# A change to a kernel

A Trainium2 kernel in Tile. Each change is traced through the code before it is run; then its result is given, and at the end why.

## The reference

~~~python
import numpy as np
import jax
import jax.numpy as jnp
def _softmax(x, axis=-1):
    return jax.nn.softmax(x, axis=axis)
def _gelu(x):
    return jax.nn.gelu(x, approximate=True)
def _silu(x):
    return jax.nn.silu(x)
def _sigmoid(x):
    return jax.nn.sigmoid(x)
def _layernorm(x, axis=-1, eps=1e-05):
    m = jnp.mean(x, axis=axis, keepdims=True)
    v = jnp.var(x, axis=axis, keepdims=True)
    return (x - m) / jnp.sqrt(v + eps)
def _scatter_add(tgt, idx, src, axis=0):
    return tgt.at[idx].add(src)
def _segment_sum(src, seg, n):
    return jax.ops.segment_sum(src, seg, n)
kernel_name = 'mk_adaln_d1_jaxref_r4_52f4b9'
def setup_inputs(seed: int=0):
    np.random.seed(seed)
    _w = jnp.asarray
    def _L0_attn_setup():
        import jax, jax.numpy as jnp
        import numpy as np
        EPS = 1e-15
        HEAD_DIM = 32
        PAD_VAL = 1.0
        key = jax.random.key(seed)
        k1, k2, k3, k4 = jax.random.split(key, 4)
        B, N, C = (2, 1024, 512)
        s = 1.0 / np.sqrt(C).astype(np.float32)
        x = jax.random.normal(k1, (B, N, C), jnp.float32)
        w_qkv = jax.random.normal(k2, (3 * C, C), jnp.float32) * s
        w_proj = jax.random.normal(k3, (C, C), jnp.float32) * s
        b_proj = jax.random.normal(k4, (C,), jnp.float32) * 0.01
        return {'x': x, 'w_qkv': w_qkv, 'w_proj': w_proj, 'b_proj': b_proj}
    _L0_attn_in = _L0_attn_setup()
    def _L0_ffn_setup():
        import jax, jax.numpy as jnp
        import numpy as np
        TOP_K = 2
        key = jax.random.key(seed)
        ks = jax.random.split(key, 4)
        G, S, F, E, H = (4, 512, 512, 8, 512)
        return {'x': jax.random.normal(ks[0], (G, S, F), dtype=jnp.float32), 'router_logits': jax.random.normal(ks[1], (F, E), dtype=jnp.float32) * 0.02, 'gating_einsum': jax.random.normal(ks[2], (E, 2, H, F), dtype=jnp.float32) * 0.02, 'linear': jax.random.normal(ks[3], (E, H, F), dtype=jnp.float32) * 0.02, 'per_expert_scale': jnp.ones((E,), dtype=jnp.float32), 'router_scale': jnp.ones((F,), dtype=jnp.float32)}
    _L0_ffn_in = _L0_ffn_setup()
    _L0_c = _w((lambda *s: np.random.randn(*s).astype(np.float32) * 0.05)(2, 512))
    _L0_wmod = _w((lambda *s: np.random.randn(*s).astype(np.float32) * 0.05)(512, 6 * 512) * 512 ** (-0.5))
    _d = {'L0_attn_x': _L0_attn_in['x'], 'L0_attn_w_qkv': _L0_attn_in['w_qkv'], 'L0_attn_w_proj': _L0_attn_in['w_proj'], 'L0_attn_b_proj': _L0_attn_in['b_proj'], 'L0_ffn_router_logits': _L0_ffn_in['router_logits'], 'L0_ffn_gating_einsum': _L0_ffn_in['gating_einsum'], 'L0_ffn_linear': _L0_ffn_in['linear'], 'L0_ffn_per_expert_scale': _L0_ffn_in['per_expert_scale'], 'L0_ffn_router_scale': _L0_ffn_in['router_scale'], 'L0_c': _L0_c, 'L0_wmod': _L0_wmod}
    _x0 = _d['L0_attn_x']
    _d['L0_attn_x'] = jax.random.normal(jax.random.fold_in(jax.random.key(seed), 1), (2, 4096, 512), dtype=_x0.dtype)
    del _x0
    return _d
def reference(L0_attn_x, L0_attn_w_qkv, L0_attn_w_proj, L0_attn_b_proj, L0_ffn_router_logits, L0_ffn_gating_einsum, L0_ffn_linear, L0_ffn_per_expert_scale, L0_ffn_router_scale, L0_c, L0_wmod):
    def _L0_attn_ref(x, w_qkv, w_proj, b_proj):
        import jax, jax.numpy as jnp
        import numpy as np
        EPS = 1e-15
        HEAD_DIM = 32
        PAD_VAL = 1.0
        B, N, C = x.shape
        d = HEAD_DIM
        h = C // d
        qkv = (x @ w_qkv.T).reshape(B, N, 3, C)
        q, k, v = (qkv[:, :, 0], qkv[:, :, 1], qkv[:, :, 2])
        def to_heads(t):
            return t.reshape(B, N, h, d).transpose(0, 2, 3, 1)
        q = jax.nn.relu(to_heads(q))
        k = jax.nn.relu(to_heads(k))
        v = to_heads(v)
        v_pad = jnp.pad(v, ((0, 0), (0, 0), (0, 1), (0, 0)), constant_values=PAD_VAL)
        vk = jnp.einsum('bhen,bhdn->bhed', v_pad, k)
        out = jnp.einsum('bhed,bhdn->bhen', vk, q)
        out = out[:, :, :-1] / (out[:, :, -1:] + EPS)
        out = out.reshape(B, C, N).transpose(0, 2, 1)
        return out @ w_proj.T + b_proj
    def _L0_ffn_ref(x, router_logits, gating_einsum, linear, per_expert_scale, router_scale):
        import jax, jax.numpy as jnp
        import numpy as np
        TOP_K = 2
        G, S, F = x.shape
        E = router_logits.shape[-1]
        H = linear.shape[1]
        k = TOP_K
        dtype = x.dtype
        var = jnp.mean(jnp.square(x.astype(jnp.float32)), axis=-1, keepdims=True)
        router_input = x * jax.lax.rsqrt(var + 1e-06).astype(dtype)
        root_size = jax.lax.rsqrt(jnp.array(F, dtype=dtype))
        router_input = router_input * root_size * router_scale.astype(dtype)
        logits = jnp.einsum('gsd,de->gse', router_input, router_logits.astype(dtype))
        logits32 = logits.astype(jnp.float32)
        probs = jax.nn.softmax(logits32, axis=-1)
        _, choices = jax.lax.approx_max_k(logits32, k=k)
        indicator = jax.nn.one_hot(choices, E, dtype=probs.dtype).sum(axis=-2)
        renorm = jnp.sum(indicator * probs, axis=-1, keepdims=True)
        renorm = jnp.where(renorm > 0.0, renorm, 1.0)
        weights = probs / renorm
        x_flat = x.reshape((-1, F))
        batch_size = G * S
        choices_flat = choices.ravel()
        xs_order = choices_flat.argsort()
        xs_reverse_argsort = xs_order.argsort()
        xs_indices = jnp.repeat(jnp.arange(batch_size), k)[xs_order]
        sorted_xs = x_flat[xs_indices, :]
        choices_oh = jax.nn.one_hot(choices, num_classes=E, dtype=jnp.int32)
        tokens_per_expert = jnp.sum(choices_oh, axis=(0, 1, 2))
        combine_weights = (choices_oh.astype(jnp.float32) * jnp.expand_dims(weights, axis=2)).sum(axis=-1).astype(weights.dtype)
        w_gate = jnp.transpose(gating_einsum, (0, 3, 1, 2)).reshape(E, F, 2 * H)
        gate_out = jax.lax.ragged_dot(sorted_xs, w_gate.astype(dtype), group_sizes=tokens_per_expert)
        gate_out = gate_out.reshape(gate_out.shape[0], 2, H)
        activation = jax.nn.gelu(gate_out[:, 0, :]) * gate_out[:, 1, :]
        expert_outputs = jax.lax.ragged_dot(activation, linear.astype(dtype), group_sizes=tokens_per_expert)
        expert_indices = jnp.repeat(jnp.arange(E), tokens_per_expert, total_repeat_length=expert_outputs.shape[0])
        expert_outputs = expert_outputs * per_expert_scale.astype(expert_outputs.dtype)[expert_indices, None]
        out = expert_outputs[xs_reverse_argsort].reshape((G, S, k, -1))
        out = jnp.einsum('blkd,blk->bld', out, combine_weights, preferred_element_type=out.dtype)
        return out
    x = L0_attn_x
    mod = (_silu(L0_c) @ L0_wmod).reshape(L0_c.shape[0], 6, 1, -1)
    sa, ca, ga, sb, cb, gb = (mod[:, 0], mod[:, 1], mod[:, 2], mod[:, 3], mod[:, 4], mod[:, 5])
    ga = (2 * (ga >= 0) - 1) * jnp.maximum(jnp.abs(ga), 0.25)
    gb = (2 * (gb >= 0) - 1) * jnp.maximum(jnp.abs(gb), 0.25)
    h = _layernorm(x, axis=-1) * (1 + ca) + sa
    x = x + ga * _L0_attn_ref(h, L0_attn_w_qkv, L0_attn_w_proj, L0_attn_b_proj)
    h = _layernorm(x, axis=-1) * (1 + cb) + sb
    x = x + gb * _L0_ffn_ref(h, L0_ffn_router_logits, L0_ffn_gating_einsum, L0_ffn_linear, L0_ffn_per_expert_scale, L0_ffn_router_scale)
    return x
_drawn_inputs = setup_inputs
def setup_inputs(seed=0):
    import zlib
    import numpy as np
    out = dict(_drawn_inputs(seed))
    spreads = {'L0_ffn_per_expert_scale': (1.0, 0.6), 'L0_ffn_router_scale': (1.0, 0.6)}
    factors = {'L0_attn_w_qkv': 8.0,
     'L0_attn_w_proj': 7.993,
     'L0_attn_b_proj': 8.0,
     'L0_ffn_router_logits': 6.807,
     'L0_ffn_gating_einsum': 5.853,
     'L0_ffn_linear': 5.858,
     'L0_c': 4.628,
     'L0_wmod': 4.646}
    for name, (base, spread) in spreads.items():
        noise = np.random.default_rng([zlib.crc32(name.encode()), seed]).standard_normal(out[name].shape)
        drawn = base * np.exp(spread * noise) if base else spread * noise
        out[name] = jnp.asarray(drawn.astype(out[name].dtype))
    for name, factor in factors.items():
        out[name] = (out[name] * factor).astype(out[name].dtype)
    return out
~~~

## The kernel

This version passes the check below. Parts that the changes do not touch are left out, as marked.

~~~python
from contextlib import ExitStack
import concourse.bass as bass
import concourse.tile as tile
from concourse import mybir
from concourse.bass import IndirectOffsetOnAxis
from concourse.masks import make_identity
from concourse._compat import with_exitstack
FP = mybir.dt.float32
I32 = mybir.dt.int32
AF = mybir.ActivationFunctionType
ALU = mybir.AluOpType
AX = mybir.AxisListType
# ... lines 13 to 15 left out
B, N, C = 2, 4096, 512
# ... lines 17 to 62 left out
):
# ... lines 64 to 141 left out
    def load_x(b, i):
        r0 = b * N + i * TB
        xt = ap.tile([P, NT, C], FP, tag="x", name=f"x_{b}_{i}", bufs=2)
        nc.sync.dma_start(
            out=xt, in_=x[r0 : r0 + TB, :].rearrange("(p t) c -> p t c", t=NT)
        )
        xin[(b, i)] = xt
# ... lines 149 to 241 left out
    GA, SB, CB, GB, BG = range(5)
# ... lines 243 to 427 left out
    batch_rows = {}
    def batch_row(n, b):
        tag = f"row{n}"
        t = (ap if n == BG else bp).tile([P, C], FP, tag=tag, name=f"{tag}_{b}")
        spread(n, b, t)
        batch_rows[n] = t
    def later_rows():
# ... lines 435 to 437 left out
        keep_row(BG, bgr)
        batch_row(BG, 0)
# ... lines 440 to 445 left out
        padi = ap.tile([P, TB], I32, tag="xh", name="padi", bufs=8)
        nc.gpsimd.iota(padi, pattern=[[1, TB]], base=NTOK, channel_multiplier=0)
        padm = temp("padm")[:, 0:2, :].rearrange("p a (j s) -> p (a j) s", s=2)
        nc.gpsimd.memset(padm, 0.0)
        nc.vector.tensor_copy(padm[:, :, 0].bitcast(I32), padi)
        nc.sync.dma_start(
            out=map_d[0 : P * TB, :].rearrange("(p j) s -> p (j s)", j=TB),
            in_=padm.rearrange("p j s -> p (j s)"),
        )
        nc.sync.dma_start(
            out=map_d[E * CAP : E * CAP + TB, :].rearrange("(o j) s -> o (j s)", o=1),
            in_=padm[0:1].rearrange("p j s -> p (j s)"),
        )
        zeros = temp("zeros").rearrange("p t c -> p (t c)")
        nc.gpsimd.memset(zeros, 0.0)
        for dst in (h2_d, out):
            nc.sync.dma_start(
                out=dst[NTOK : NTOK + TB, :].rearrange("(p t) c -> p (t c)", t=NT),
                in_=zeros,
            )
    def weight_sums():
        jobs = []
        for e in range(E):
            rows = slice(e * P, (e + 1) * P)
            for m in range(2):
                src = wgate[rows, m * 4 * KH * QN : (m + 1) * 4 * KH * QN]
                r0 = (2 * e + m) * P
                jobs.append((src, wgsum_d[r0 : r0 + P, :], True))
            jobs.append((wlin[rows, :], wlsum_d[rows, :], False))
        def load(n):
            raw = temp(f"wraw_{n}")
            nc.sync.dma_start(out=raw.rearrange("p q n -> p (q n)"), in_=jobs[n][0])
            return raw
        ready = [load(0), load(1)]
        yield
        for n, (_, dst, left) in enumerate(jobs):
            raw = ready.pop(0)
            a, b, c, d = (raw[:, q, :] for q in range(4))
            if left:
                steps = (
                    (c, d, c, ALU.add), (d, a, d, ALU.subtract),
                    (a, c, a, ALU.subtract), (b, b, a, ALU.subtract),
                )
            else:
                steps = (
                    (a, d, a, ALU.subtract), (d, c, d, ALU.subtract),
                    (c, c, a, ALU.subtract), (b, b, c, ALU.subtract),
                )
            for to, one, two, op in steps:
                nc.gpsimd.tensor_tensor(to, one, two, op)
            nc.sync.dma_start(out=dst, in_=raw.rearrange("p q n -> p (q n)"))
            if n + 2 < len(jobs):
                ready.append(load(n + 2))
            yield
    q_d = dram.tile([B * NBLK * P, NT * C], FP, tag="qd", name="q_d")
    xb_d = dram.tile([NTOK, C], FP, tag="xbd", name="xb_d")
    xl = bp.tile([P, B * NBLK * NT, EX], FP, tag="xl", name="xl")
    prepared = {}
    def prepare(b, i):
        xt = xin[(b, i)]
        name = f"{b}_{i}"
        s6 = ap.tile([P, NT, nc.vector.BN_STATS_DIM], FP, tag="bn6", name=f"bn6_{name}", bufs=2)
        mv = ap.tile([P, NT, 2], FP, tag="mv", name=f"mv_{name}", bufs=4)
        shift = ap.tile([P, NT], FP, tag="shift", name=f"shift_{name}", bufs=2)
        for t in range(NT):
            tc.keep_in_program_order(nc.vector.bn_stats(s6[:, t, :], xt[:, t, :]))
            nc.vector.bn_aggr(mv[:, t, :], s6[:, t, :])
        nc.scalar.activation(mv[:, :, 1], mv[:, :, 1], AF.Sqrt, bias=eps_ln)
        nc.vector.reciprocal(mv[:, :, 1], mv[:, :, 1])
        t0 = (b * NBLK + i) * NT
        nc.vector.tensor_scalar(xl[:, t0 : t0 + NT, E], mv[:, :, 0], -1.0, None, ALU.mult)
        nc.vector.tensor_tensor(shift, xl[:, t0 : t0 + NT, E], mv[:, :, 1], ALU.mult)
        xh = []
        for t in range(NT):
            h = row("xh", f"xh_{b}_{i}_{t}", 8, ap)
            nc.scalar.activation(
                h, xt[:, t, :], AF.Identity, bias=shift[:, t : t + 1], scale=mv[:, t, 1:2]
            )
            xh.append(h)
        prepared[(b, i)] = (xh, mv)
# ... lines 526 to 532 stand in the diff
        )
    turned = {}
    def turned_sums(b, i):
        xT = xturn.pop((b, i))
        if b:
            xs = a0.tile([P, KC, TB], FP, tag="tmp", name=f"xs_{b}_{i}", bufs=2)
        else:
            xs = a0.tile([P, KC - 1, TB], FP, tag="xs", name=f"xs_{b}_{i}")
        s7, s6, s3 = (xs[:, n].rearrange("p (k n) -> p k n", k=KH) for n in range(3))
        x00, x01 = xT[:, 0:KH, 0:QN], xT[:, KH:, 0:QN]
        x10, x11 = xT[:, 0:KH, QN:], xT[:, KH:, QN:]
        nc.gpsimd.tensor_tensor(s7, x00, x10, ALU.subtract)
        nc.gpsimd.tensor_tensor(x10, x10, x11, ALU.add)
        nc.gpsimd.tensor_tensor(s6, x10, x00, ALU.subtract)
        nc.gpsimd.tensor_tensor(s3, x01, s6, ALU.subtract)
        turned[(b, i)] = {1: x00, 2: x01, 3: s3, 4: x11, 5: x10, 6: s6, 7: s7}
    def first(b, i, acc, ksum):
        xh, mv = prepared.pop((b, i))
        xs = turned.pop((b, i))
        ks, qs = {}, {}
        out_of = (ks, qs)
        tile0 = (b * NBLK + i) * NT
        alone = b == 0 and i == 0
        def banks_of(m, c):
            n = c if alone else m
            tags = ("one", "two") if alone or c == 0 else ("two", "one")
            return [place(n, tag, f"p{m}{tag}_{b}_{i}_{c}") for tag in tags]
        def lane(m, c):
            one, two = banks_of(m, c)
            at = E if m else 0
            top, low = slice(0, QN), slice(QN, C)
            for t in (c, c + 2):
                if m:
                    out_of[m][t] = row("qo", f"q_{b}_{i}_{t}", 4, ap)
                else:
                    out_of[m][t] = row("k", f"k_{b}_{i}_{t}", 4, ap)
            upper_t, lower_t = out_of[m][c], out_of[m][c + 2]
            def product(s, to):
                f = forms[m, s]
                a = at - (AHEAD.get(s, 0) if m else 0)
                for k in range(KH):
                    nc.tensor.matmul(
                        to[:, a : a + f.shape[2]], xs[s][:, k, c * P : (c + 1) * P],
                        f[:, k, :],
                        start=(k == 0 and s in (1, 2, 7)), stop=(k == KH - 1 and s in (2, 4, 3)),
                        skip_group_check=True,
                    )
            def keep(t, cols, src, new):
                to = out_of[m][t][:, cols]
                nc.vector.scalar_tensor_tensor(
                    to, src[:, at : at + QN], mv[:, t, 1:2],
                    bias[m, b][:, cols] if new else to, ALU.mult, ALU.add,
                )
            def logits(t, src, c0, new):
                to = xl[:, tile0 + t, 0:E]
                if new:
                    nc.vector.tensor_copy(to, src[:, c0 : c0 + E])
                else:
                    nc.vector.tensor_tensor(to, src[:, c0 : c0 + E], to, ALU.add)
            behind = at + QN
            for s in ORDER:
                to = two if s in (2, 7, 4) else one
                product(s, to)
                if s == 1:
                    keep(c, top, to, True)
                    if m:
                        logits(c, to, 0, True)
                elif s == 2:
                    keep(c, top, to, False)
                    if m:
                        logits(c, to, behind, False)
                elif s == 6:
                    keep(c + 2, top, to, True)
                elif s == 7:
                    keep(c + 2, low, to, True)
                elif s == 5:
                    keep(c + 2, low, to, False)
                    if m:
                        logits(c + 2, to, behind, True)
                elif s == 4:
# ... lines 613 to 617 left out
                yield
# ... lines 619 to 633 left out
        ):
            going = [lane(*l) for l in lanes]
            for n, s in enumerate(ORDER):
                for g in going:
                    next(g)
                if n == len(ORDER) - 1:
                    for g in going:
                        next(g, None)
                yield
        for g in range(KC):
# ... lines 644 to 653 left out
            yield
# ... lines 655 to 726 left out
    def load_xb(b, i):
        r0 = b * N + i * TB
        xt = bk.tile([P, NT, C], FP, tag="xb", name=f"xb_{b}_{i}", bufs=2)
        nc.sync.dma_start(
            out=xt, in_=xb_d[r0 : r0 + TB, :].rearrange("(p t) c -> p t c", t=NT)
        )
        xatt[(b, i)] = xt
    tokens = {}
    def attend(b, i, kall, gm):
        r0 = b * N + i * TB
        xt = xatt[(b, i)]
# ... lines 738 to 746 left out
        lm, var, _ = tokens[group_of[blk][0]]
        j0 = (blk - group_of[blk][0]) * NT
        def weigh(t):
# ... lines 750 to 752 left out
            tc.keep_in_program_order(nc.vector.tensor_tensor(qk, qt, kall, ALU.mult))
# ... lines 754 to 774 left out
        def project(t):
# ... lines 776 to 785 left out
            nc.vector.tensor_tensor(
                xt[:, t, :], po[:, C // 2 : C // 2 + C], xt[:, t, :], ALU.add
# ... lines 788 to 792 left out
            nc.scalar.activation(
                sq, xt[:, t, :], AF.Square, bias=lm[:, j, E : E + 1],
                accum_out=var[:, j : j + 1],
            )
        for step in range(NT + 2):
# ... lines 798 to 805 left out
            if step == NT + 1:
                nc.scalar.dma_start(
                    out=out[r0 : r0 + TB, :].rearrange("(p t) c -> p t c", t=NT), in_=xt
                )
            yield
    def second_norm(b, i):
        xt = xatt.pop((b, i))
# ... lines 813 to 821 left out
        for step in range(NT + 2):
            if step < NT:
                j = j0 + step
                nc.vector.scalar_tensor_tensor(
                    h2[:, step, :], xt[:, step, :], lm[:, j, E : E + 1], batch_rows[CB],
                    ALU.add, ALU.mult,
                )
                nc.vector.scalar_tensor_tensor(
                    h2[:, step, :], h2[:, step, :], var[:, j : j + 1], batch_rows[SB],
# ... lines 831 to 845 left out
            yield
# ... lines 847 to 932 left out
            return got
        def over_k(a):
            return a.unsqueeze(1).to_broadcast([P, TOPK, nt * E])
        pk = chosen(over_k(pr.rearrange("p t e -> p (t e)")), "pk")
        ren = tl([P, nt], "ren")
        nc.vector.tensor_tensor(ren, pk[:, 0], pk[:, 1], ALU.add)
        bad = tl([P, nt], "bad")
        nc.vector.tensor_scalar(bad, ren, 0.0, None, ALU.is_le)
        nc.vector.tensor_tensor(ren, ren, bad, ALU.max)
        nc.vector.reciprocal(ren, ren)
        prod = tl([P, TOPK * nt, E], "prod")
        nc.vector.tensor_tensor(
            prod,
            oh.rearrange("p k t e -> p (k t) e"),
            pes_sb.unsqueeze(1).to_broadcast([P, TOPK * nt, E]),
            ALU.mult,
        )
        sc = tl([P, TOPK, nt], "sc")
        nc.vector.tensor_reduce(sc.rearrange("p k t -> p (k t)"), prod, AX.X, ALU.add)
        nc.vector.tensor_tensor(
            pk, pk, ren.unsqueeze(1).to_broadcast([P, TOPK, nt]), ALU.mult
        )
        pair = tl([P, TOPK, nt, 2], "pair", 3)
        nc.vector.tensor_tensor(pair[:, :, :, 1], pk, sc, ALU.mult)
        nc.vector.tensor_scalar(
            pair[:, :, :, 0].bitcast(I32), iota_tok[:, :, 0:nt], float(blk * TB), None, ALU.add
        )
        rank = chosen(over_k(prk), "rank")
        slot = tl([P, TOPK, nt], "slot", 3, I32)
        nc.vector.scalar_tensor_tensor(slot, idx, float(CAP), rank, ALU.mult, ALU.add)
        for k in range(TOPK):
            for t in range(nt):
                ins = nc.gpsimd.indirect_dma_start(
                    out=map_d,
                    out_offset=IndirectOffsetOnAxis(ap=slot[:, k, t : t + 1], axis=0),
                    in_=pair[:, k, t, :],
                    in_offset=None,
                )
                tc.declare_no_dep(ins.ins, group="slots", reason="disjoint slots")
                tc.add_to_no_dep_group("slots", ins.ins)
                scatters.append(ins.ins)
    order = [(b, i) for b in range(B) for i in range(NBLK)]
    group_of = {}
    for n in range(len(order)):
        alone = n % NBLK >= NBLK - 2
        group_of[n] = [n] if alone else [n - n % 2, n - n % 2 + 1]
    sums = {}
    SEVEN = 7
    FIRST_STEPS = 2 * SEVEN + KC
    def firsts():
        wsums = weight_sums()
        mod_columns(1)
        scaled(0, mean_all(0, 0))
        mod_columns(0)
        fixed_rows(0)
        turned_sums(0, 0)
        prepare(0, 0)
        for m in (2, 3, 5):
            load_mod(m)
        for n, (b, i) in enumerate(order):
            if i == 0:
                sums[b] = (
                    ap.tile([P, KC, C], FP, tag="acc", name=f"acc_{b}"),
                    ap.tile([P, C], FP, tag="ksum", name=f"ksum_{b}"),
                )
            steps = first(b, i, *sums[b])
            done = 0
            if n == 0:
                for _ in range(SEVEN):
                    next(steps)
                    yield
                fixed_rows(1)
                mean = mean_row(1, 0)
                mod_row(4)
                load_wot()
                router_columns()
                scaled(1, mean)
                for _ in range(SEVEN):
                    next(steps)
                    yield
# ... lines 1013 to 1019 stand in the diff
                b1, i1 = order[n + 1]
                if b1:
                    turned_sums(b1, i1)
# ... lines 1023 to 1035 stand in the diff
                elif n and done in (0, SEVEN, 2 * SEVEN):
                    next(wsums, None)
                if done == 2 * SEVEN:
                    if n and n + 2 < len(order):
                        load_turned(*order[n + 2])
                    if n + 1 < NBLK:
                        turned_sums(*order[n + 1])
                    if n == NBLK - 1:
                        fetch_forms()
                next(steps)
                done += 1
                yield
            next(steps, None)
    def seconds(b):
        merged = merge(b, *sums.pop(b))
        load_xb(b, 0)
        for n in range(2):
            load_q(b, n)
        for i in range(NBLK + 1):
            going = []
            if i < NBLK:
                going.append(attend(b, i, *merged))
            if i:
                going.append(second_norm(b, i - 1))
            for _ in range(NT + 2):
                for g in going:
                    next(g)
                yield
    def totals(name):
        ps = bank(f"ptot_{name}")
        nc.tensor.matmul(ps[:, 0:E], ones, count["cum"], start=True, stop=True)
        tot = lists.tile([P, E], FP, tag=f"tot_{name}", name=f"tot_{name}")
        nc.vector.tensor_copy(tot, ps[:, 0:E])
        return tot
    iota_p = iota([P, 1], [[0, 1]], 1, "iota_p", lists)
    tri = iota([P, E, E], [[1, E], [-1, E]], 0, "tri", lists)
    nc.vector.tensor_scalar(tri, tri, 0.0, None, ALU.is_ge)
    def units_of(mt, count, width, name):
        most = CAP // width
        marks = iota([P, most], [[width, most]], 0, "marks" + name, mt)
        below = mt.tile([P, E, most], FP, tag="below", name="below" + name)
        nc.vector.tensor_tensor(
            below,
            marks.unsqueeze(1).to_broadcast([P, E, most]),
            count.unsqueeze(2).to_broadcast([P, E, most]),
            ALU.is_lt,
        )
        n = mt.tile([P, E], FP, tag="n" + name, name="n" + name)
        nc.vector.tensor_reduce(n, below, AX.X, ALU.add)
        return n
    def first_units(mt, n, length, name):
        def meta(shape, tag):
            return mt.tile(shape, FP, tag=tag + name, name=tag + name)
        upto = meta([P, E, E], "upto")
        nc.vector.tensor_tensor(upto, tri, n.unsqueeze(1).to_broadcast([P, E, E]), ALU.mult)
        ends = meta([P, E], "ends")
        nc.vector.tensor_reduce(ends, upto, AX.X, ALU.add)
        iota_j = iota([P, length], [[1, length]], 0, "iota_j" + name, mt)
        ends_j = ends.unsqueeze(1).to_broadcast([P, length, E])
        past = meta([P, length, E], "past")
        nc.vector.tensor_tensor(
            past, ends_j, iota_j.unsqueeze(2).to_broadcast([P, length, E]), ALU.is_le
        )
        ej = meta([P, length], "ej")
        nc.vector.tensor_reduce(ej, past, AX.X, ALU.add)
        nc.vector.tensor_tensor(past, past, ends_j, ALU.mult)
        lj = meta([P, length], "lj")
        nc.vector.tensor_reduce(lj, past, AX.X, ALU.max)
        nc.vector.tensor_tensor(lj, iota_j, lj, ALU.subtract)
        used = lists.tile([P, E], FP, tag="used" + name, name="used" + name)
        nc.vector.tensor_tensor(used, ends, n, ALU.subtract)
        nc.vector.tensor_scalar(used, used, float(length), None, ALU.min)
        nc.vector.scalar_tensor_tensor(used, ends, float(length), used, ALU.min, ALU.subtract)
        return ej, lj, used, ends
    def behind(mt, ej, lj, skip, length, name):
        own = mt.tile([P, length, E], FP, tag="own" + name, name="own" + name)
        nc.vector.tensor_tensor(
            own,
            ej.unsqueeze(2).to_broadcast([P, length, E]),
            iota_e.unsqueeze(1).to_broadcast([P, length, E]),
            ALU.is_equal,
        )
        nc.vector.tensor_tensor(
            own, own, skip.unsqueeze(1).to_broadcast([P, length, E]), ALU.mult
        )
        past = mt.tile([P, length], FP, tag="skipped" + name, name="skipped" + name)
        nc.vector.tensor_reduce(past, own, AX.X, ALU.add)
        nc.vector.tensor_tensor(lj, lj, past, ALU.add)
    def at_padding(mt, ej, lj, length, name):
        there = mt.tile([P, length], FP, tag="there" + name, name="there" + name)
        nc.vector.tensor_scalar(there, ej, E - 0.5, None, ALU.is_lt)
        nc.vector.tensor_tensor(lj, lj, there, ALU.mult)
    def rows(mt, ej, lj, length, width, name):
        at = mt.tile([P, length], FP, tag="at" + name, name="at" + name)
        nc.vector.scalar_tensor_tensor(at, ej, float(CAP // width), lj, ALU.mult, ALU.add)
# ... lines 1131 to 1174 left out
    def late_lists(mt):
# ... lines 1176 to 1178 left out
        ej, lj, used, _ = first_units(mt, n, NLATE, "l")
# ... lines 1180 to 1182 left out
        yield
# ... lines 1184 to 1187 left out
        ej, lj, _, ends = first_units(mt, ns, NSMALL, "s")
# ... lines 1189 to 1263 left out
    def seven(name, left, right, quarters):
# ... lines 1265 to 1281 left out
        yield
        u2 = plus("part", m1, product(6))
        yield
        p5 = product(5)
        u4 = plus("part", u2, p5)
        yield
        u3 = plus("part", u2, product(7))
        c11 = plus("quar", u3, p5)
        yield
        c00 = plus("quar", m1, product(2))
        yield
        c01 = plus("quar", u4, product(3))
        yield
# ... lines 1295 to 1320 left out
    def turn_big(j):
        xg = head.pop(j)
        xT = ew.tile([P, KC, TB], FP, tag="xT", name=f"xT_{j}", bufs=1)
        for k in range(KC):
            pt = psum["t"].tile([P, TB], FP, tag="tr", name=f"px_{j}_{k}")
            for t in range(NT):
# ... lines 1327 to 1329 left out
                if NEARLY <= j <= NEARLY + 1:
                    tc.keep_in_program_order(ins)
# ... lines 1332 to 1342 left out
    def gate_big(j, m):
# ... lines 1344 to 1347 left out
        yield from seven(
# ... lines 1349 to 1372 left out
    def linear_big(j):
        a, w = acts.pop(j), lin_w.pop(j)
        quarters = []
        yield from seven(
# ... lines 1377 to 1388 left out
    def block(j):
# ... lines 1390 to 1392 left out
        yield from gate_big(j, 0)
        if more:
            fetch_gate(j + 1, 0)
        yield
        yield from gate_big(j, 1)
# ... lines 1398 to 1401 left out
        yield
        if more:
            turn_big(j + 1)
        yield
        yield from linear_big(j)
        if more:
            fetch_lin(j + 1)
        yield
# ... lines 1410 to 1464 left out
    def smalls(count):
        for j in range(count + 1):
# ... lines 1467 to 1470 left out
            yield
# ... lines 1472 to 1477 left out
            yield
    def in_turn(one, count_one, other, count_other, to_end=True):
        done = 0
        for n in range(1, count_one + 1):
            next(one, None)
            while done < count_other * n // count_one:
                next(other, None)
                done += 1
        for g in (other, one)[: 1 + to_end]:
            for _ in g:
                pass
    def second_passes():
        yield from seconds(0)
# ... lines 1491 to 1495 left out
    for _ in range(per_batch):
        next(a)
    in_turn(a, per_batch - FIRST_STEPS, second_passes(), (NBLK + 1) * (NT + 2) + 1)
    z = seconds(1)
    next(z)
# ... lines 1501 to 1517 left out
    def blocks(j0, j1):
        for j in range(j0, j1):
            yield from block(j)
# ... lines 1521 to 1526 left out
    next(small_lists)
    fetch_big_map(NEARLY)
    fetch_big_rows(NEARLY)
    for _ in small_lists:
        pass
# ... lines 1532 to 1534 left out
    for _ in early:
        pass
# ... lines 1537 to 1599 left out
~~~

## The check

Each version is built for the chip and then run in the instruction-level simulator with its race detector on. The run must end, and the outputs must be finite and agree with the reference within bounds. A version can fail by a data race, a semaphore race, a deadlock, NaN or inf, wrong values, a read of memory that it has not written, or a refusal by the build. The simulator fills memory that was never written with NaN and refuses most reads of bytes that still belong to an earlier tile. Tile gives a tile its slot at its first write; tiles of one tag take their slots in the order in which the code first writes them, while other ready work may be reordered; a deadlock over slots is found when the kernel is built.

## Change 1, to the kernel above

~~~diff
--- before.py
+++ after.py
@@ -526,7 +526,10 @@
     def residual(b, i):
         xt = xin.pop((b, i))
         for t in range(NT):
-            nc.vector.tensor_tensor(xt[:, t, :], xt[:, t, :], batch_rows[BG], ALU.add)
+            tc.keep_in_program_order(
+                nc.vector.tensor_tensor(xt[:, t, :], xt[:, t, :], batch_rows[BG], ALU.add)
+            )
+            yield
         r0 = b * N + i * TB
         nc.sync.dma_start(
             out=xb_d[r0 : r0 + TB, :].rearrange("(p t) c -> p t c", t=NT), in_=xt
@@ -1013,7 +1016,8 @@
                 done = 2 * SEVEN
                 load_turned(*order[2])
                 later_rows()
-                residual(0, 0)
+                for _ in residual(0, 0):
+                    pass
             if n + 2 < len(order):
                 load_x(*order[n + 2])
             if n + 1 < len(order):
@@ -1023,13 +1027,15 @@
                 prepare(b1, i1)
                 if i1 == 0:
                     batch_row(BG, b1)
-                residual(b1, i1)
+                adding = residual(b1, i1)
             if n == 0:
                 padding()
             if n == 1:
                 for p in range(2):
                     scaled_later(p)
             while done < FIRST_STEPS:
+                if n == 0 or done % 3 == 1:
+                    next(adding, None)
                 if n == 0 and done == 2 * SEVEN:
                     for _ in range(4):
                         next(wsums, None)
~~~

### Trace

1. The hunks in diff order:
 - Hunk 1: `residual` becomes a generator. Each of its NT in-place adds on `xt` (tag "x", SBUF) is wrapped in `tc.keep_in_program_order` and followed by `yield`. The `nc.sync.dma_start` into `xb_d` still follows the loop.
 - Hunk 2: `residual(0, 0)` is drained by a `for` loop.
 - Hunk 3: `residual(b1, i1)` is only created, as `adding`. Inside `while done < FIRST_STEPS`, `next(adding, None)` runs on every trip when n == 0, otherwise when `done % 3 == 1`.
 - No PSUM bank, tag, shape or explicit semaphore changes.

2. Constants. `x10 = xT[:, 0:KH, QN:]` must match `xT[:, 0:KH, 0:QN]` in width, so TB = 2·QN. The slice `top, low = slice(0, QN), slice(QN, C)` is used with 256-wide halves, so QN = 256 and TB = 512. With `"(p t) c -> p t c"` over P = 128, NT = 4. NBLK = N / TB = 8, and `order` has 16 entries. The slice `xs[s][:, k, c * P : ...]` and `KC` over C = 512 give KC = 4, so FIRST_STEPS = 2·7 + 4 = 18.

3. How many `next` calls does one `residual` need? Calls 1 to 4 each issue one add (t = 0..3) and stop at the `yield`. The store is reached only by call 5. Five calls are needed.

4. Block (0,0): `for _ in residual(0, 0): pass` resumes until StopIteration, so four adds and the store of rows 0..511 are issued. This closes.

5. A middle trip, n = 5: `done` starts at 0 and runs to 17. `done % 3 == 1` holds at 1, 4, 7, 10, 13, 16, which is six calls. The adds fall at 1, 4, 7, 10, the store at 13, and the call at 16 takes the default None. This closes for n = 1..14, which covers blocks 2 to 15.

6. Last trip, n = 15: `n + 1 < len(order)` is false, so `adding` keeps the exhausted generator from n = 14. `next(adding, None)` returns None, so no exception and no second store occur.

7. First trip, n = 0: `done = 2 * SEVEN` sets 14 before the loop. `adding = residual(0, 1)`. The trips are done = 14, 15, 16, 17, one call each:
 - 14: add t = 0
 - 15: add t = 1
 - 16: add t = 2
 - 17: add t = 3, suspended at the fourth `yield`
 Then `done` is 18 and the loop ends. Is a fifth call made anywhere? After the loop only `next(steps, None)` runs, which belongs to `first`. On n = 1, `adding = residual(b1, i1)` rebinds the name to block (0,2) and drops the suspended generator. Closing a generator does not run the statements after its `yield`. The store for block (0,1) is never issued.

8. Who else could write those bytes? The rows are r0 = 0·4096 + 1·512, so `xb_d[512:1024, :]`. The tile is `dram.tile([NTOK, C], ...)`, and the only printed writer is the store in `residual`. `padding` fills only `h2_d`, `out` and `map_d`. The reader is `load_xb(b, i)`, which takes `xb_d[r0 : r0 + TB, :]`. The printed call is `load_xb(b, 0)`; the call for i = 1 lies in left-out lines of `attend`, but `attend(0, 1)` opens with `xt = xatt[(b, i)]`, which `load_xb(0, 1)` alone sets. So rows 512..1023 are read with nothing written there. `project` then adds into `xt`, and the block goes to `out`.

9. Remaining places. Are the operands of delayed adds still right? `load_x(*order[n + 2])` needs a slot of tag "x" with bufs=2. Before block n+2 loads in trip n, block n was popped and stored in trip n-1 (done = 13), so no tile is held across its reuse in those trips. For block (0,1), the last accesses are its adds, whose release does not need a store. No slot cycle is seen.

10. `batch_rows[BG]` is read when each add is traced. On n = 7, `batch_row(BG, b1)` runs before the first `next`, and block 7 finished its adds in trip 6. The right row is used for each batch. `prepare` reads `xt` in code before the adds overwrite it, and Tile's access tracking orders that write after the reads.

11. The wrapped adds are VectorE operations with SBUF inputs starting at partition 0, as before. VectorE is a strict FIFO by the Trainium skill's TensorE page, and the new calls are placed in code order next to the first product's operations, which read other tiles. No ordering contradiction is visible in the printed lines.

12. Weighing: the lost store for block (0,1) is a matter of Python counting, four calls against five needed, and holds on every schedule. The build has nothing in the printed lines to refuse. The forecast is that the load of `xb_d[512:1024]` reads DRAM that was never written; its NaN fill would otherwise spread into `out`. The read is met first, ahead of NaN in results.

Verdict before the run: it reads memory that it has not written, or goes out of bounds (chance of passing: 3 in 100).

### Result

The version produced NaN or inf.

~~~text
NonfiniteError: xb_d_184 has 262144 nan elements, 100%
~~~

## Trying a fix

Step 7 names the fault. The message's 262144 NaN elements in xb_d_184 are 512 × 512, exactly the block (0,1) whose store is lost. The repair must run `adding` to its end before the name is rebound; a drain after the loop does so whatever the call count.

~~~diff
--- before.py
+++ after.py
@@ -1053,4 +1053,6 @@
                 yield
             next(steps, None)
+            for _ in adding:
+                pass
     def seconds(b):
         merged = merge(b, *sums.pop(b))
~~~

Block (0,1) gets its fifth resume at the end of trip 0, so its store is issued before `load_x(*order[3])` asks for that tile's slot. In every later trip `adding` is already exhausted and the drain does nothing. No tile or space is added. What remains is an order conflict between the wrapped adds and left-out lines, which the first fault could have hidden; the slots and reads in the printed lines show none. Chance of passing: 91 in 100.

The patched version passed the check.

The pass confirms that issuing the store of block (0,1) cures the fault; the patched version was not run on a chip. The drain adds no wait of its own and keeps the spread adds and their program order. It gives up nothing of the change: in trip 0 the store comes after the last step, and in later trips the drain finds `adding` exhausted. The printed lines show no other place to mend.

## Why change 1 failed

By Python's generator semantics, code after the last `yield` runs only on one more resume, and dropping a suspended generator does not run it. Before the change `residual` was a plain function, so one call issued the adds and the store. A chip would be harmed too (not run): no printed line writes those DRAM rows otherwise, so the attention residual would be added to whatever they held.

The trace in hindsight. The cause was right, but the kind of failure forecast was not: the check reported NaN in `xb_d`, where the verdict expected a read of unwritten memory to be reported. Steps 3 and 7 decided it and hold. Step 12 is right that the fault shows at `xb_d` and not first in `out`. Step 8 rested in part on the left-out call of `load_xb` for i = 1. Steps 9 and 11 rested on printed lines only, so they left slot and ordering questions open.

To carry over. When straight-line code is turned into a generator advanced by a counted loop, count the resumes for every trip, the shortened first one included, against the yields plus one, because anything after the last `yield` needs one more; or drain the generator before it is dropped.
